# Graph network layers over sorted edges, with edge MLPs and node updates

A Trainium2 kernel in raw Bass, and a series of changes to it. Each change is traced through the code, then its result is given.

The kernel ranks 50,176 padded edges, writes sorted edge records, and then runs gathers, segment sums, MLPs and layer norms over 392 tiles of 128 edges, mostly taken in groups of 7. Each phase opens a block. Depending on the phase, the sync queue loads tiles, the Pool issues indirect gathers and scatters, TensorE multiplies by selection matrices, and the Vector and Scalar engines do the arithmetic. Most buffers are doubled or quadrupled, and explicit semaphores count single steps or 16 per DMA; `turns` runs the first trip with a Python integer and the rest in a loop. A `carry` row passes partial sums from one 128-edge tile to the next through `s_row0` and `s_carry`. Phase semaphores come from two alternating sets, and `clear_previous` clears the set that the phase before used.

## The inputs

The reference program's inputs, by name, type and shape:

~~~text
x: float32 [100000, 64]
src: int32 [50000]
dst: int32 [50000]
edge_attr_32: float32 [50000, 32]
L1_gnn_W1n: float32 [64, 128]
L1_gnn_b1n: float32 [128]
L1_gnn_W2n: float32 [128, 64]
L1_gnn_b2n: float32 [64]
L1_gnn_W1e: float32 [32, 64]
L1_gnn_b1e: float32 [64]
L1_gnn_W2e: float32 [64, 64]
L1_gnn_b2e: float32 [64]
L1_gnn_res_w: float32 [1]
L1_gnn_dp_scale: float32 [1]
L1_gnn_gamma: float32 [64]
L1_gnn_beta: float32 [64]
~~~

## The kernel

This version passes the check below. Parts that the changes do not touch are left out, as marked.

~~~python
from contextlib import ExitStack
import concourse.bass as bass
from concourse import mybir
F32 = mybir.dt.float32
I32 = mybir.dt.int32
ALU = mybir.AluOpType
ACT = mybir.ActivationFunctionType
AX_X = mybir.AxisListType.X
P = 128
C = 64
CE = 32
N = 100000
E0 = 50000
T = 392
E = T * P
NC = 782
NP = NC * P
PADKEY = NP - 1
G = 7
NG = T // G
GC = G * C
HALF = T // 2
ZROW = E
TROWS = E + P
SKIP = float(1 << 20)
EPS = 1e-5
SLOPE = 0.1
TB = 98
NTB = T // TB
DCH = 17
NDC = NC // DCH
DW = 8 + C
assert NG % 2 == 0 and NDC % 2 == 0 and NTB * TB == T and NDC * DCH == NC
class Phase:
# ... lines 35 to 38 left out
    def sem(self, name):
        mine = self.sets[self.n % 2]
        if name not in mine:
            mine[name] = self.ctx.enter_context(self.nc.semaphore(f"{name}_{self.n % 2}"))
        return mine[name]
    def landed(self, name, total):
        if name not in self.kept:
            self.kept[name] = Landed(self.ctx.enter_context(self.nc.semaphore(name)))
        return self.kept[name].next(total)
    def clear_previous(self, sp):
        if self.n:
            for s in self.sets[1 - self.n % 2].values():
                sp.sem_clear(s)
class Landed:
    def __init__(self, sem):
        self.sem, self.at, self.end = sem, 0, 0
    def next(self, total):
        self.at, self.end = self.end, self.end + total
        return self
def wait_apart(eng, passed, *waits):
    for sem, value in waits:
        eng.wait_ge(sem, value)
    eng.sem_inc(passed, 1)
class Chain:
    def __init__(self, eng, sem, base=0):
        self.eng, self.sem, self.base, self.n = eng, sem, base, 0
    def do(self, ins):
        ins.then_inc(self.sem, 1)
        self.n += 1
    def wait(self):
        self.eng.wait_ge(self.sem, self.base + self.n)
def turns(eng, n, body):
    body(0)
    with eng.Fori(1, n) as i:
        body(i)
def later(i):
    return not isinstance(i, int) or i > 0
def reused(i, b, n):
    return later(i) or b >= n
def bcast(ap, n):
    return ap.unsqueeze(2).to_broadcast([ap.shape[0], ap.shape[1], n])
def program(nc, x, src, dst, attr_t, w1n, b1n, w2n, b2n, w1e, b1e, w2e, b2e, res_w, dp_scale, gamma, beta, out):
    with ExitStack() as ctx:
        def sb(name, shape, dt=F32):
            return ctx.enter_context(nc.sbuf_tensor(name, shape, dt))
        def psum(name, shape):
            return ctx.enter_context(nc.psum_tensor(name, shape, F32))
        def dram(name, shape):
            return nc.dram_tensor(name, shape, F32).ap()
# ... lines 88 to 115 left out
        TS = T + 2 * G
# ... lines 117 to 123 left out
        WORK = 14600
# ... lines 125 to 166 left out
        def keys():
# ... lines 168 to 173 left out
            with nc.Block() as block:
# ... lines 175 to 197 left out
                def _(pool):
                    nc.gpsimd.memset(zeros[:], 0.0).then_inc(s_zero, 1)
                    nc.gpsimd.memset(ident[:], 0.0).then_inc(s_const, 1)
                    for m in (tri, strict, lower, upper, ones_row):
                        nc.gpsimd.memset(m[:], 1.0).then_inc(s_const, 1)
                    pool.wait_ge(s_const, 6)
                    for m, op, fill in ((ident, ALU.not_equal, 1.0), (tri, ALU.is_ge, 0.0), (strict, ALU.is_gt, 0.0)):
                        nc.gpsimd.affine_select(out=m[:], in_=m[:], compare_op=op, fill=fill, base=0,
                                                pattern=[[1, P]], channel_multiplier=-1).then_inc(s_const, 1)
                    nc.gpsimd.affine_select(out=upper[:], in_=upper[:], compare_op=ALU.is_gt, fill=0.0, base=0,
                                            pattern=[[1, P]], channel_multiplier=-1).then_inc(s_const, 1)
                    nc.gpsimd.affine_select(out=lower[:], in_=lower[:], compare_op=ALU.is_gt, fill=0.0, base=0,
                                            pattern=[[-1, P]], channel_multiplier=1).then_inc(s_const, 1)
                    pool.wait_ge(s_const, 11)
                @block.vector
                def _(dve):
                    dve.wait_ge(s_in, 32)
                    for a in range(2):
                        nc.vector.tensor_copy(rowf[:, a, :], raw[:, a, :]).then_inc(s_conv, 1)
                    for a in range(2):
                        dve.wait_ge(s_turn, NTB * (a + 1))
                        nc.vector.tensor_copy(key[:, a, :], bank[a][:, 0:T]).then_inc(s_col, 1)
                    dve.wait_ge(s_col, 2)
                @block.tensor
                def _(pe):
                    pe.wait_ge(s_conv, 2)
                    pe.wait_ge(s_const, 11)
                    for a in range(2):
                        for b in range(NTB):
                            nc.tensor.transpose(bank[a][:, b * TB:(b + 1) * TB], rowf[:, a, b * P:(b + 1) * P],
                                                ident[0:TB, 0:TB]).then_inc(s_turn, 1)
        def ranks():
# ... lines 230 to 247 left out
            with nc.Block() as block:
                @block.sync
                def _(sp):
                    ph.clear_previous(sp)
                    def load(i, b):
                        if later(i):
                            sp.wait_ge(s_pair, i * 16 + 8 * b - 8)
                        for a in range(2):
                            for h in range(2):
                                sp.dma_start(kr[:, b, 2 * a + h, :],
                                             keyrow[a].rearrange("(h s e) -> h s e", h=2, e=P)
                                             [h, bass.ds(i * 2 + b, 1), :].to_broadcast([P, P])
                                             ).then_inc(s_row[b], 16)
                    def both(i):
                        load(i, 0)
                        load(i, 1)
                    turns(sp, HALF // 2, both)
                @block.scalar
                def _(act):
                    z = z0.rearrange("(p c) d -> p (c d)", p=P)
                    for k in range(C):
                        act.dma_start(z[:, k * NC:(k + 1) * NC], zeros[:]).then_inc(s_clear, 16)
                    act.wait_ge(s_clear, 16 * C)
                @block.gpsimd
                def _(pool):
                    with pool.Fori(0, HALF // 2) as i:
                        for b in range(2):
                            wait_apart(pool, ph.sem("passed_pool"), (s_gidx, i * 2 + b + 1))
                            for j in range(4):
                                wait_apart(pool, ph.sem("passed_pool"), (put_out[j].sem, i * 32 + 16 * b))
                                nc.gpsimd.indirect_dma_start(
                                    got[:, b, j:j + 1], None, count[j],
                                    bass.IndirectOffsetOnAxis(ap=gidx[:, b, j:j + 1], axis=0)).then_inc(got_in[j].sem, 16)
                            for j in range(4):
                                wait_apart(pool, ph.sem("passed_pool"), (s_new[j], i * 2 + b + 1), (s_sidx, i * 2 + b + 1))
                                nc.gpsimd.indirect_dma_start(
                                    count[j], bass.IndirectOffsetOnAxis(ap=sidx[:, b, j:j + 1], axis=0),
                                    val[:, b, j:j + 1], None, bounds_check=NP - 1, oob_is_err=False
                                ).then_inc(put_out[j].sem, 16)
                    for j in range(4):
                        pool.wait_ge(put_out[j].sem, 16 * HALF)
                @block.vector
                def _(dve):
                    def pairs(s, uses, b, first):
                        dve.wait_ge(s_row[b], uses * 64)
                        col = bass.ds(s, 1)
                        for j in range(4):
                            a, h = j // 2, j % 2
# ... lines 296 to 300 left out
                        if not first:
                            for j in range(4):
                                dve.wait_ge(put_out[j].sem, s * 16 - 16)
                        nc.vector.tensor_scalar(four(gidx[:, b, :]), keyc[:, :, :, col], 1.0, None, ALU.mult).then_inc(s_gidx, 1)
                        nc.vector.tensor_scalar(four(last[:, b, :]), afterc[:, :, :, col], 1.0, SKIP, ALU.min,
                                                ALU.mult).then_inc(s_last, 1)
                        dve.wait_ge(s_last, s + 1)
                        nc.vector.tensor_tensor(four(sidx[:, b, :]), four(last[:, b, :]), keyc[:, :, :, col],
                                                ALU.add).then_inc(s_sidx, 1)
                    def update(s, b):
                        col = bass.ds(s, 1)
                        for j in range(4):
                            dve.wait_ge(got_in[j].sem, s * 16 + 16)
                            nc.vector.scalar_tensor_tensor(
                                val[:, b, j:j + 1], got[:, b, j:j + 1], 1.0, rankc[:, j // 2, j % 2, col],
                                ALU.add, ALU.add).then_inc(s_new[j], 1)
                        dve.wait_ge(s_new[3], s + 1)
                        nc.vector.tensor_tensor(rankc[:, :, :, col], rankc[:, :, :, col], four(got[:, b, :]),
                                                ALU.add).then_inc(s_rank, 1)
# ... lines 320 to 327 left out
                    update(HALF - 1, 1)
                    dve.wait_ge(s_rank, HALF)
        def edge_mlp():
            ph.next()
# ... lines 332 to 346 left out
                def _(sp):
                    ph.clear_previous(sp)
                    sp.dma_start(w1, w1e).then_inc(s_w, 16)
                    sp.dma_start(w2, w2e).then_inc(s_w, 16)
                    sp.dma_start(b1, b1e.unsqueeze(1)).then_inc(s_w, 16)
                    sp.dma_start(b2, b2e.unsqueeze(0)).then_inc(s_w, 16)
                    def load(i):
                        for b in range(2):
                            g = i * 2 + b
                            if later(i):
                                sp.wait_ge(s_z, g - 1)
                            sp.dma_start(at[b], attr_t[:, bass.ds(g * (G * P), G * P)]).then_inc(s_in[b], 16)
                    turns(sp, NG // 2, load)
# ... lines 360 to 382 left out
                def _(act):
                    act.wait_ge(s_w, 64)
                    def bias(i):
                        for b in range(2):
                            act.wait_ge(s_z, i * 2 + b + 1)
                            if later(i):
                                act.wait_ge(s_hid, i * 2 + b - 1)
                            for h in range(2):
                                ins = nc.scalar.activation(z[b][:, h, :], bank[2 * b + h][0:C, 0:GC], ACT.Identity,
                                                           bias=b1)
                            ins.then_inc(s_act, 1)
                    turns(act, NG // 2, bias)
                @block.vector
                def _(dve):
                    def both(i):
                        for b in range(2):
                            dve.wait_ge(s_act, i * 2 + b + 1)
                            if later(i):
                                dve.wait_ge(s_mm, i * 2 + b - 1)
                            zf = z[b].rearrange("p h e -> p (h e)")
                            nc.vector.scalar_tensor_tensor(hid[b], zf, SLOPE, zf, ALU.mult, ALU.max).then_inc(s_hid, 1)
                        for b in range(2):
                            dve.wait_ge(s_mm, i * 2 + b + 1)
                            if later(i):
                                dve.wait_ge(stored[b].sem, i * 16)
                            nc.vector.tensor_scalar(ft[b].rearrange("p k d -> p (k d)"), bank[4 + b][:, 0:GC],
                                                    dp_col[:], None, ALU.mult).then_inc(s_out, 1)
                    turns(dve, NG // 2, both)
                @block.gpsimd
                def _(pool):
                    with pool.Fori(0, NG // 2) as i:
                        for b in range(2):
                            pool.wait_ge(s_out, i * 2 + b + 1)
                            pool.dma_start(e_view[i * 2 + b], ft[b]).then_inc(stored[b].sem, 16)
                    for b in range(2):
                        pool.wait_ge(stored[b].sem, 16 * (NG // 2))
        def offsets():
# ... lines 420 to 426 left out
            with nc.Block() as block:
                @block.sync
                def _(sp):
                    ph.clear_previous(sp)
                    for j in range(4):
                        sp.dma_start(cnt[:, j, :], count[j].rearrange("(p c) o -> p (c o)", p=P)).then_inc(s_in, 16)
                    sp.wait_ge(s_dve, 18)
                    sp.dma_start(node_tab.rearrange("(p c) f -> p c f", p=P), tab).then_inc(s_out, 16)
                    sp.wait_ge(s_out, 16)
                @block.tensor
                def _(pe):
                    pe.wait_ge(s_dve, 12)
                    nc.tensor.matmul(bank[0][:, 0:2], strict[:], scan[1][:, :, NC - 1], start=True, stop=True
                                     ).then_inc(s_pe, 1)
# ... lines 441 to 470 left out
        def records():
# ... lines 472 to 485 left out
            with nc.Block() as block:
                @block.sync
                def _(sp):
                    ph.clear_previous(sp)
                    def load(i):
                        for b in range(2):
                            if later(i):
                                sp.wait_ge(put_out[b].sem, i * (16 * 2 * G))
                            sp.dma_start(drec[b][:, :, 8:DW], e_view[i * 2 + b]).then_inc(s_feat[b], 16)
                    turns(sp, NG // 2, load)
                @block.gpsimd
                def _(pool):
                    def both(i):
                        for b in range(2):
                            wait_apart(pool, ph.sem("passed_pool"), (s_stage, i * 2 + b + 1),
                                       *([(s_ready, i * 2 + b - 1)] if later(i) else []))
                            for a in range(2):
                                for k in range(G):
                                    nc.gpsimd.indirect_dma_start(
                                        got[b][:, a, k, :], None, node_tab,
                                        bass.IndirectOffsetOnAxis(ap=gidx[b][:, a, k:k + 1], axis=0)
                                    ).then_inc(got_in[b].sem, 16)
                        for b in range(2):
                            wait_apart(pool, ph.sem("passed_pool"), (s_feat[b], i * 16 + 16), (s_ready, i * 2 + b + 1))
                            for k in range(G):
                                nc.gpsimd.indirect_dma_start(
                                    s_rec, bass.IndirectOffsetOnAxis(ap=pidx[b][:, 0, k:k + 1], axis=0),
                                    srec[b][:, k, :], None).then_inc(put_out[b].sem, 16)
                                nc.gpsimd.indirect_dma_start(
                                    d_rec, bass.IndirectOffsetOnAxis(ap=pidx[b][:, 1, k:k + 1], axis=0),
                                    drec[b][:, k, :], None).then_inc(put_out[b].sem, 16)
                    turns(pool, NG // 2, both)
                    for b in range(2):
                        pool.wait_ge(put_out[b].sem, 16 * 2 * G * (NG // 2))
                @block.vector
                def _(dve):
                    def stage(g, b):
                        nc.vector.tensor_scalar(gidx[b], key[:, :, bass.ds(g * G, G)], 1.0, None, ALU.mult).then_inc(s_stage, 1)
                    def group(i, b, half, n0, again):
                        c = Chain(dve, s_dve, n0)
                        g = i * 2 + b
                        cols = bass.ds(g * G, G)
                        dve.wait_ge(got_in[b].sem, i * (16 * 2 * G) + 16 * 2 * G)
                        if again:
                            stage(g + 2, b)
                        if later(i):
                            dve.wait_ge(put_out[b].sem, i * (16 * 2 * G))
                        for a, rec in ((0, srec[b]), (1, drec[b])):
                            own = got[b][:, a, :, 3 * a:3 * a + 3]
# ... lines 535 to 562 left out
                            else:
                                row.then_inc(s_ready, 1)
                        return c.n
                    for b in range(2):
# ... lines 567 to 572 left out
                    mid = NG // 4
                    def both(half, i0):
                        def body(i):
                            for b in range(2):
                                n0 = (i - i0) * (2 * per[half]) + (mid * 2 * per[0] if half else 0) + b * per[half]
                                n = group(i, b, half, n0, True)
                                assert n == per[half], n
                        return body
# ... lines 581 to 600 left out
                def _(sp):
                    ph.clear_previous(sp)
                    for m, r in zip(meta, (s_rec, d_rec)):
                        sp.dma_start(m[:, :, 0:5], r[:, 0:5].rearrange("(t p) f -> p t f", p=P)).then_inc(s_in, 16)
                    sp.wait_ge(s_rows, 2 * NTB)
                    for a in range(2):
                        sp.dma_start(skey[a].rearrange("(b p e) -> p b e", b=NTB, p=TB),
                                     rows[:, a, :].rearrange("p (b e) -> p b e", b=NTB)).then_inc(s_put, 16)
                    sp.wait_ge(s_put, 32)
                    sp.wait_ge(s_z, 1)
                    for a in range(2):
                        v = skey[a].rearrange("(t e) -> e t", e=P)
                        sp.dma_start(ends[:, 0, a, :], v[0:1, :], allow_slow_non_contiguous=True).then_inc(s_ft, 16)
                        sp.dma_start(ends[:, 1, a, 1:T], v[P - 1:P, 0:T - 1], allow_slow_non_contiguous=True).then_inc(s_ft, 16)
                @block.tensor
                def _(pe):
                    pe.wait_ge(s_dve, 2)
                    for a in range(2):
                        for b in range(NTB):
                            nc.tensor.transpose(bank[4 * a + b][0:TB, 0:P], skey_col[:, a, b * TB:(b + 1) * TB],
                                                ident[:]).then_inc(s_turn, 1)
# ... lines 622 to 654 left out
        def hop(a, source, idx, norm=False, fresh=False, to_table=None, to_nodes=None):
            ph.next()
            NB = 4
# ... lines 658 to 674 left out
            sums = [bank[b][:, 0:GC] for b in range(2)]
            def groups(eng, body):
                def turn(i):
                    for b in range(NB):
                        body(i, b, i * NB + b)
                turns(eng, NG // NB, turn)
            with nc.Block() as block:
                @block.sync
                def _(sp):
                    ph.clear_previous(sp)
                    def load(i, b, g):
                        if reused(i, b, 2):
                            sp.wait_ge(s_sel, g - 1)
                        load_keys(sp, a, g, kr[b % 2], s_kr[b % 2])
                    groups(sp, load)
                @block.scalar
                def _(act):
                    if to_table is not None:
                        view = to_table[0:E, :].rearrange("(g k p) d -> g p k d", k=G, p=P)
                        with act.Fori(0, NG // 2) as i:
                            for b in range(2):
                                if norm:
                                    root(act, st, G, roots, i * 2 + b)
                                act.wait_ge(s_tab, i * 2 + b + 1)
                                act.dma_start(view[i * 2 + b], tb[b]).then_inc(s_st[b], 16)
                        for b in range(2):
                            act.wait_ge(s_st[b], 16 * (NG // 2))
                @block.gpsimd
                def _(pool):
                    def scatter(g, b):
                        wait_apart(pool, ph.sem("passed_pool"), (s_scat, g + 1))
                        for k in range(G):
                            nc.gpsimd.indirect_dma_start(
                                to_nodes, bass.IndirectOffsetOnAxis(ap=sidx[b][:, k:k + 1], axis=0),
                                tb[b][:, k, :], None, bounds_check=NP - 1, oob_is_err=False).then_inc(put_out[b].sem, 16)
                    def gather(i, b, g):
                        wait_apart(pool, ph.sem("passed_pool"), (s_stage, g + 1), *([(s_sum, g - (NB - 1))] if later(i) else []))
                        for k in range(G):
                            nc.gpsimd.indirect_dma_start(
                                got[b][:, k, :], None, source,
                                bass.IndirectOffsetOnAxis(ap=gidx[b][:, k:k + 1], axis=0)).then_inc(got_in[b].sem, 16)
                        if to_nodes is not None and (later(i) or b):
                            scatter(g - 1, (b - 1) % 2)
                    groups(pool, gather)
                    if to_nodes is not None:
                        scatter(NG - 1, (NG - 1) % 2)
                        for b in range(2):
                            pool.wait_ge(put_out[b].sem, put_out[b].end)
                @block.tensor
                def _(pe):
                    def sum_group(i, b, g):
                        pe.wait_ge(s_sel, g + 1)
                        if reused(i, b, 2):
                            pe.wait_ge(s_acc, g - 1)
                        for k in range(G):
                            pe.wait_ge(s_row0, g * G + k + 1)
                            row = got[b][:, k, :]
                            nc.tensor.matmul(carry, sel[b % 2][:, k, P - 1:P], row, start=True, stop=True
                                             ).then_inc(s_carry, 1)
                            mm = nc.tensor.matmul(sums[b % 2][:, k * C:(k + 1) * C], sel[b % 2][:, k, :], row,
                                                  start=True, stop=True)
                        mm.then_inc(s_sum, 1)
                    groups(pe, sum_group)
                @block.vector
                def _(dve):
                    PER = 1 + (7 if norm else 0)
                    def stage(g, b):
                        nc.vector.tensor_scalar(gidx[b], idx[:, bass.ds(g * G, G)], 1.0, None, ALU.mult).then_inc(s_stage, 1)
                    def group(i, b, g):
                        b2, cols = b % 2, bass.ds(g * G, G)
                        c = Chain(dve, s_dve, g * PER)
                        dve.wait_ge(s_kr[b2], (i * 2 + b // 2) * 16 + 16)
                        if reused(i, b, 2):
                            dve.wait_ge(s_sum, g - 1)
                        select(c, a, g, kr[b2], sel[b2], s_sel)
                        dve.wait_ge(got_in[b].sem, i * (16 * G) + (got_in[b].at + 16 * G))
                        stage(g + 2, (b + 2) % NB)
                        if norm:
                            layernorm(c, got[b], xc, sq, st, G, roots, g, dst_=got[b])
                        assert c.n == PER, c.n
                        for k in range(G):
                            t = g * G + k
                            dve.wait_ge(s_carry, t)
                            nc.vector.scalar_tensor_tensor(
                                got[b][0:1, k, :], carry, first_same[0:1, a, bass.ds(t, 1)], got[b][0:1, k, :],
                                ALU.mult, ALU.add).then_inc(s_row0, 1)
                        dve.wait_ge(s_sum, g + 1)
                        ps = sums[b2].rearrange("p (k d) -> p k d", k=G)
                        if to_table is not None:
                            if reused(i, b, 2):
                                dve.wait_ge(s_st[b2], (i * 2 + b // 2) * 16)
                            nc.vector.tensor_tensor(tb[b2], ps, bcast(rdeg[:, a, cols], C), ALU.mult
# ... lines 767 to 771 left out
                        if to_nodes is not None:
                            if reused(i, b, 2):
                                dve.wait_ge(put_out[b2].sem, (i * 2 + b // 2) * (16 * G) + put_out[b2].at)
                            dve.wait_ge(s_acc, g + 1)
                            nc.vector.tensor_scalar(sidx[b2], scat_idx[:, a, cols], 1.0, None, ALU.mult).then_inc(s_zero, 1)
                            nc.vector.tensor_tensor(tb[b2], acc[:, cols, :], bcast(rdeg[:, a, cols], C), ALU.mult
                                                    ).then_inc(s_scat, 1)
                    nc.vector.memset(carry, 0.0).then_inc(s_zero, 1)
                    dve.wait_ge(s_zero, 1)
# ... lines 781 to 793 left out
        def nodes_after_first():
# ... lines 795 to 804 left out
            PER = 9
            with nc.Block() as block:
                @block.sync
                def _(sp):
                    ph.clear_previous(sp)
                    def load(i):
                        for b in range(2):
                            if later(i):
                                sp.wait_ge(s_out[b], i * 16)
                            sp.dma_start(cur[b], vx[i * 2 + b]).then_inc(s_in[b], 16)
                            sp.dma_start(zz[b], vz[i * 2 + b]).then_inc(s_in[b], 16)
                    turns(sp, NDC // 2, load)
                @block.vector
                def _(dve):
                    with dve.Fori(0, NDC // 2) as i:
                        for b in range(2):
                            c = Chain(dve, s_dve, i * (2 * PER) + b * PER)
                            dve.wait_ge(s_in[b], i * 32 + 32)
                            light_update(c, cur[b], h, zz[b], xc, sq, st, roots, i * 2 + b)
                            assert c.n == PER
                            dve.sem_inc(s_done, 1)
                @block.scalar
                def _(act):
                    with act.Fori(0, NDC // 2) as i:
                        for b in range(2):
                            root(act, st, DCH, roots, i * 2 + b)
                            act.wait_ge(s_done, i * 2 + b + 1)
                            act.dma_start(v1[i * 2 + b], cur[b]).then_inc(s_out[b], 16)
                    for b in range(2):
                        act.wait_ge(s_out[b], 16 * (NDC // 2))
        def nodes_alone():
# ... lines 836 to 845 left out
            PER = 7 + 7 + 3 + 8 + 8
            with nc.Block() as block:
                @block.sync
                def _(sp):
                    ph.clear_previous(sp)
                    def load(i):
                        for b in range(2):
                            if later(i):
                                sp.wait_ge(s_out[b], i * 16)
                            sp.dma_start(cur[b], v1[i * 2 + b]).then_inc(s_in[b], 16)
                    turns(sp, NDC // 2, load)
# ... lines 857 to 876 left out
                def _(act):
                    with act.Fori(0, NDC // 2) as i:
                        for b in range(2):
                            for r in range(4):
                                root(act, st, DCH, roots, i * 8 + b * 4 + r)
                            act.wait_ge(s_done, i * 2 + b + 1)
                            act.dma_start(vo[i * 2 + b], cur[b]).then_inc(s_out[b], 16)
                    for b in range(2):
                        act.wait_ge(s_out[b], 16 * (NDC // 2))
        def mlp_layer():
            ph.next()
# ... lines 888 to 913 left out
            oview = xd.rearrange("(g k p) f -> g p k f", k=G, p=P)
            def pair(eng, body):
                def turn(i):
                    for b in range(2):
                        body(i, b, i * 2 + b)
                turns(eng, NG // 2, turn)
            with nc.Block() as block:
                @block.sync
                def _(sp):
                    ph.clear_previous(sp)
                    sp.dma_start(w1, w1n).then_inc(s_w, 16)
                    sp.dma_start(w2, w2n).then_inc(s_w, 16)
                    sp.dma_start(b1, b1n.unsqueeze(1)).then_inc(s_w, 16)
                    sp.dma_start(b2, b2n.unsqueeze(0)).then_inc(s_w, 16)
                    def load(i, b, g):
                        if later(i):
                            sp.wait_ge(s_sel, g - 1)
                            sp.wait_ge(s_msg, g - 1)
                        load_keys(sp, 1, g, kr[b], s_kr[b])
                        sp.dma_start(fe[b], fview[g][:, :, 8:DW]).then_inc(s_fe[b], 16)
                    pair(sp, load)
                @block.gpsimd
                def _(pool):
                    def gather(i, b, g):
                        wait_apart(pool, ph.sem("passed_pool"), (s_stage, g + 1), *([(s_out, g - 1)] if later(i) else []))
                        for r in range(2):
                            for k in range(G):
                                nc.gpsimd.indirect_dma_start(
                                    got[b][:, r, k, :], None, x1,
                                    bass.IndirectOffsetOnAxis(ap=gidx[b][:, r, k:k + 1], axis=0)
                                ).then_inc(got_in[b].sem, 16)
                    pair(pool, gather)
                @block.tensor
                def _(pe):
                    pe.wait_ge(s_w, 64)
                    def products(i, b, g):
                        wait_apart(pe, ph.sem("passed_pe"), (s_h, g + 1), *([(s_ht, g)] if reused(i, b, 1) else []))
                        for k in range(G):
                            for_bank = bank[k // 4][0:C, (k % 4) * P:(k % 4 + 1) * P]
                            mm = nc.tensor.transpose(for_bank, h[:, k, :], ident[:])
                        mm.then_inc(s_turn, 1)
                        pe.wait_ge(s_ht, g + 1)
                        if reused(i, b, 1):
                            pe.wait_ge(s_zb, g)
                        for r in range(2):
                            mm = nc.tensor.matmul(bank[2 + r][:, 0:GC], w1, ht[:, r, :], start=True, stop=True)
                        mm.then_inc(s_z, 1)
                        pe.wait_ge(s_hid, g + 1)
                        if reused(i, b, 1):
                            pe.wait_ge(s_msg, g)
                        for k in range(G):
                            t = xt[:, k * C:(k + 1) * C]
                            nc.tensor.matmul(t, hid[:, k * P:(k + 1) * P], w2, start=True, stop=False)
                            mm = nc.tensor.matmul(t, ones_row[:], b2, start=False, stop=True)
                        mm.then_inc(s_xt, 1)
                        pe.wait_ge(s_sel, g + 1)
                        if reused(i, b, 1):
                            pe.wait_ge(s_out, g)
                        for k in range(G):
                            pe.wait_ge(s_row0, g * G + k + 1)
                            nc.tensor.matmul(carry, sel[b][:, k, P - 1:P], msg[b][:, k, :], start=True, stop=True
                                             ).then_inc(s_carry, 1)
                            mm = nc.tensor.matmul(sums[:, k * C:(k + 1) * C], sel[b][:, k, :], msg[b][:, k, :],
                                                  start=True, stop=True)
                        mm.then_inc(s_sum, 1)
                    pair(pe, products)
                @block.scalar
                def _(act):
                    act.wait_ge(s_w, 64)
                    def copies(i, b, g):
# ... lines 984 to 988 left out
                        nc.scalar.activation(flat[:, 0:4 * P], bank[0][0:C, :], ACT.Copy)
                        nc.scalar.activation(flat[:, 4 * P:G * P], bank[1][0:C, 0:3 * P], ACT.Copy).then_inc(s_ht, 1)
                        if reused(i, b, 1):
                            root(act, st, G, roots, g * 3 - 1)
# ... lines 993 to 998 left out
                        if reused(i, b, 1):
                            root(act, st, G, roots, g * 3)
                            act.wait_ge(s_out, g)
                            act.dma_start(oview[g - 1], o[(b - 1) % 2]).then_inc(s_st[(b - 1) % 2], 16)
                    pair(act, copies)
                    for r in range(2):
                        root(act, st, G, roots, 3 * NG - 2 + r)
                    act.wait_ge(s_out, NG)
                    act.dma_start(oview[NG - 1], o[1]).then_inc(s_st[1], 16)
                    for b in range(2):
                        act.wait_ge(s_st[b], 16 * (NG // 2))
                @block.vector
                def _(dve):
                    dve.wait_ge(s_w, 64)
                    def stage(g, b):
                        cols = bass.ds(g * G, G)
                        nc.vector.tensor_scalar(gidx[b][:, 0, :], src_idx[:, cols], 1.0, None, ALU.mult).then_inc(s_zero, 1)
                        nc.vector.tensor_scalar(gidx[b][:, 1, :], dst_idx[:, cols], 1.0, None, ALU.mult).then_inc(s_stage, 1)
                    def front(i, b, g, n0):
                        k = g * 3 - 2 if reused(i, b, 1) else 0
                        c = Chain(dve, s_dve, n0)
                        dve.wait_ge(s_kr[b], i * 16 + 16)
                        if later(i):
                            dve.wait_ge(s_sum, g - 1)
                        select(c, 1, g, kr[b], sel[b], s_sel)
                        dve.wait_ge(got_in[b].sem, i * (32 * G) + 32 * G)
                        if reused(i, b, 1):
                            dve.wait_ge(s_turn, g)
# ... lines 1027 to 1029 left out
                    def back(i, b, g, n0, last):
# ... lines 1031 to 1035 left out
                        layernorm(c, got[b][:, 1], xc, sq, st, G, roots, k, dst_=o[b])
                        dve.wait_ge(s_sum, g + 1)
                        c.do(nc.vector.scalar_tensor_tensor(o[b], ps, res_col[:], o[b], ALU.mult, ALU.add))
                        c.wait()
# ... lines 1040 to 1044 left out
                        if not last:
                            stage(g + 2, b)
                        nc.vector.tensor_tensor(o[b], o[b], got[b][:, 1], ALU.add).then_inc(s_out, 1)
                        return c.n
                    def middle(i, b, g):
# ... lines 1050 to 1052 left out
                        zf = zb.rearrange("p r e -> p (r e)")
                        nc.vector.scalar_tensor_tensor(hid, zf, SLOPE, zf, ALU.mult, ALU.max).then_inc(s_hid, 1)
                        dve.wait_ge(s_xt, g + 1)
                        dve.wait_ge(s_fe[b], i * 16 + 16)
                        nc.vector.tensor_tensor(msg[b], xt[:, 0:GC].rearrange("p (k d) -> p k d", k=G), fe[b], ALU.mult
                                                ).then_inc(s_msg, 1)
                        dve.wait_ge(s_msg, g + 1)
                        for k in range(G):
                            t = g * G + k
                            dve.wait_ge(s_carry, t)
                            nc.vector.scalar_tensor_tensor(
                                msg[b][0:1, k, :], carry, first_same[0:1, 1, bass.ds(t, 1)], msg[b][0:1, k, :],
                                ALU.mult, ALU.add).then_inc(s_row0, 1)
                    nc.vector.memset(carry, 0.0).then_inc(s_zero, 1)
                    dve.wait_ge(s_zero, 1)
                    stage(0, 0)
                    stage(1, 1)
                    F, B = 1 + 7, 7 + 1 + 7 + 2
                    assert front(0, 0, 0, 0) == F
# ... lines 1072 to 1084 left out
                    back(i - 1, 1, NG - 1, i * (2 * (F + B)) - B, True)
                    dve.wait_ge(s_out, NG)
        DG = 2 * G
        ND = T // DG
        def between(update, final):
# ... lines 1090 to 1103 left out
            s_st = [ph.landed(f"b_put{b}", stores * (ND // 2)).sem if final else ph.sem(f"b_st{b}") for b in range(2)]
            def pair(eng, body):
                def turn(i):
                    for b in range(2):
                        body(i, b, i * 2 + b)
                turns(eng, ND // 2, turn)
            with nc.Block() as block:
                @block.sync
                def _(sp):
                    ph.clear_previous(sp)
                    def load(i, b, g):
                        if later(i):
                            sp.wait_ge(s_st[b], i * stores)
                            sp.wait_ge(s_done, g - 1)
                        sp.dma_start(cur[b], vx[g]).then_inc(s_in[b], 16)
                    pair(sp, load)
                @block.vector
                def _(dve):
                    dve.wait_ge(s_cols, 1)
                    nc.vector.reciprocal(sqd, isq).then_inc(s_cols, 1)
                    nc.vector.tensor_scalar(qsq, isq, 0.25, None, ALU.mult).then_inc(s_cols, 1)
                    dve.wait_ge(s_cols, 3)
                    def group(i, b, g):
                        c = Chain(dve, s_dve, g * per)
                        cols = bass.ds(g * DG, DG)
                        dve.wait_ge(s_in[b], i * 16 + 16)
                        if later(i):
                            dve.wait_ge(s_st[b], i * stores)
                        if final and reused(i, b, 1):
                            dve.wait_ge(s_done, g)
                        if update:
                            c.do(nc.vector.tensor_tensor(h, acc[:, cols, :], bcast(qsq[:, cols], C), ALU.mult))
                            if final:
                                c.do(nc.vector.tensor_scalar(sidx[b], scat_idx[:, 1, cols], 1.0, None, ALU.mult))
                                c.wait()
                                nc.vector.tensor_tensor(cur[b], cur[b], h, ALU.add).then_inc(s_done, 1)
                                assert c.n == per
                                return
                            c.wait()
# ... lines 1143 to 1149 left out
                        assert c.n == per, c.n
                    pair(dve, group)
                if final:
                    @block.scalar
                    def _(act):
                        nc.scalar.activation(isq, rdeg[:, 1, :], ACT.Sqrt).then_inc(s_cols, 1)
                    @block.gpsimd
                    def _(pool):
                        def scatter(i, b, g):
                            wait_apart(pool, ph.sem("passed_pool"), (s_done, g + 1))
                            for k in range(DG):
                                nc.gpsimd.indirect_dma_start(
                                    out, bass.IndirectOffsetOnAxis(ap=sidx[b][:, k:k + 1], axis=0),
                                    cur[b][:, k, :], None, bounds_check=NP - 1, oob_is_err=False).then_inc(s_st[b], 16)
                        pair(pool, scatter)
                        for b in range(2):
                            pool.wait_ge(s_st[b], stores * (ND // 2))
                else:
                    @block.scalar
                    def _(act):
                        nc.scalar.activation(isq, rdeg[:, 1, :], ACT.Sqrt).then_inc(s_cols, 1)
                        def store(i, b, g):
                            root(act, st, DG, roots, g)
                            act.wait_ge(s_done, g + 1)
                            act.dma_start(vt[g], y[b]).then_inc(s_st[b], 16)
                            if update:
                                act.dma_start(vx[g], cur[b]).then_inc(s_st[b], 16)
                        pair(act, store)
                        for b in range(2):
                            act.wait_ge(s_st[b], stores * (ND // 2))
# ... lines 1180 to 1197 left out
def kernel(x, src, dst, edge_attr_32, L1_gnn_W1n, L1_gnn_b1n, L1_gnn_W2n, L1_gnn_b2n, L1_gnn_W1e, L1_gnn_b1e,
# ... lines 1199 to 1216 left out
    args = [nc.dram_tensor(n, a.shape, mybir.dt.from_np(a.dtype), kind="ExternalInput").ap() for n, a in arrays.items()]
    args.append(nc.dram_tensor("nodes_out", (NP, C), F32, kind="ExternalOutput").ap())
# ... lines 1219 to 1222 left out
~~~

## The check

Each version is built for the chip and then run in the instruction-level simulator with its race detector on. The run must end, and the outputs must be finite and agree with the reference within bounds. A version can fail by a data race (a PSUM bank conflict among them), a semaphore race, a deadlock, NaN or inf, wrong values, a read of memory that it has not written, or a refusal by the build. The simulator fills memory that was never written with NaN and refuses most reads of bytes that still belong to an earlier tile.

## Change 1, to the kernel above

~~~diff
--- before.py
+++ after.py
@@ -497,7 +497,7 @@
                 def _(pool):
                     def both(i):
                         for b in range(2):
-                            wait_apart(pool, ph.sem("passed_pool"), (s_stage, i * 2 + b + 1),
+                            wait_apart(pool, s_stage, (s_stage, i * 2 + b + 1),
                                        *([(s_ready, i * 2 + b - 1)] if later(i) else []))
                             for a in range(2):
                                 for k in range(G):
~~~

In `records`, the Pool's wait before the node gathers now ends by incrementing `s_stage`, which `stage` on the Vector engine also increments, instead of `passed_pool`. Two things are to be checked: whether `s_stage` reaching `i * 2 + b + 1` still means that `gidx[b]` has been staged for that group, and whether increments of `s_stage` from two engines leave every wait on it well ordered.

`stage` writes `gidx[b]` with one `tensor_scalar` that adds 1 to `s_stage`. In trip 0 the Pool at `b` = 0 waits for 1, which only the Vector engine can have supplied. `eng.sem_inc(passed, 1)` then raises the same `s_stage`, so the count can be 2 with only group 0 staged. At `b` = 1 the wait is for 0 * 2 + 1 + 1 = 2 and passes at once. `later(0)` is false, so `s_ready` is not waited on either. The Pool issues 14 gathers that read `gidx[1]`, and nothing orders them after the `tensor_scalar` that writes it.

With two engines adding, the count no longer says how many groups are staged: after n Pool waits it runs n ahead of the Vector engine. From trip 1 on the list also holds `(s_ready, i * 2 + b - 1)`, and a finished group has run `stage(g + 2, b)`, so those gathers are still ordered. The gathers of group 1 have no such second wait, and their index read races with the Vector write.

Verdict: it fails with a data race.

Result: the version failed with a data race.

~~~text
RaceCondition: Single-core race (core 0)
READ(work) without proper synchronization with prior op WRITE(work) which is DVE instruction #3286, but this READ is only synchronized with DVE instructions through #3285.
Prior Instruction I-1415 : DVE TensorScalarPtr out=[dt.int32@work_set+14:[[14600, 128], [1, 14]]] in=[dt.float32@key_set+7:[[784, 128], [392, 2], [1, 7]], 1] op0=AluOpType.mult reverse0=False op1=AluOpType.bypass reverse1=False apply_transpose=False is_tensor_scalar_addr=False is_scalar_tensor_tensor=False is_tensor_tensor_scan=False negate_second_output=False  update:S[d_stage_0]++1
[cut]
~~~

## Change 2, to the kernel above

~~~diff
--- before.py
+++ after.py
@@ -754,7 +754,8 @@
                         assert c.n == PER, c.n
                         for k in range(G):
                             t = g * G + k
-                            dve.wait_ge(s_carry, t)
+                            if reused(i, b, 1) or k:
+                                dve.wait_ge(s_carry, t)
                             nc.vector.scalar_tensor_tensor(
                                 got[b][0:1, k, :], carry, first_same[0:1, a, bass.ds(t, 1)], got[b][0:1, k, :],
                                 ALU.mult, ALU.add).then_inc(s_row0, 1)
@@ -1059,7 +1060,8 @@
                         dve.wait_ge(s_msg, g + 1)
                         for k in range(G):
                             t = g * G + k
-                            dve.wait_ge(s_carry, t)
+                            if reused(i, b, 1) or k:
+                                dve.wait_ge(s_carry, t)
                             nc.vector.scalar_tensor_tensor(
                                 msg[b][0:1, k, :], carry, first_same[0:1, 1, bass.ds(t, 1)], msg[b][0:1, k, :],
                                 ALU.mult, ALU.add).then_inc(s_row0, 1)
~~~

In `hop` and `mlp_layer`, the Vector engine's wait on `s_carry` is skipped for `k` equal to 0 in the first group. Two things are to be checked: whether the skipped waits are only those whose value `t` is 0, and whether the first `scalar_tensor_tensor` remains ordered after the memset of `carry` and the writes of `got[b]` or `msg[b]`.

`reused(i, b, 1)` is false only when `i` is the Python integer 0 and `b` is 0, since `later` is true for a loop register and for any positive integer. In `hop`, `turns` passes that integer to its first body alone, giving `g` = 0 * 4 + 0. In `middle` the same pair waits for `s_fe[0]` to reach 16, the first load, which is group 0. With `k` = 0 the skipped value is `t` = 0 * 7 + 0 = 0. A count is never below 0, so that wait never held anything. Every `t` from 1 to 391 is still waited for.

`nc.vector.memset(carry, 0.0).then_inc(s_zero, 1)` is followed by `dve.wait_ge(s_zero, 1)` ahead of every group. In `hop` the wait on `got_in[b].sem` asks for 16 * 7 = 112 past `.at`, so all seven gathers have landed in `got[b]`. In `middle`, `dve.wait_ge(s_msg, g + 1)` follows the product that writes `msg[b]`. TensorE writes `carry` for tile 0 only once `s_row0` reaches 1, which this first update supplies. None of these orders uses `s_carry`, and where `norm` is set the layer norm's write of `got[b]` had no order from a wait for 0 either.

Verdict: it passes the check.

Result: the version passed the check.

## Change 3, to the kernel above

~~~diff
--- before.py
+++ after.py
@@ -55,10 +55,10 @@
     def next(self, total):
         self.at, self.end = self.end, self.end + total
         return self
-def wait_apart(eng, passed, *waits):
+def wait_apart(eng, known, *waits):
+    eng.wait_ge(known, 1)
     for sem, value in waits:
         eng.wait_ge(sem, value)
-    eng.sem_inc(passed, 1)
 class Chain:
     def __init__(self, eng, sem, base=0):
         self.eng, self.sem, self.base, self.n = eng, sem, base, 0
@@ -272,14 +272,14 @@
                 def _(pool):
                     with pool.Fori(0, HALF // 2) as i:
                         for b in range(2):
-                            wait_apart(pool, ph.sem("passed_pool"), (s_gidx, i * 2 + b + 1))
+                            wait_apart(pool, s_gidx, (s_gidx, i * 2 + b + 1))
                             for j in range(4):
-                                wait_apart(pool, ph.sem("passed_pool"), (put_out[j].sem, i * 32 + 16 * b))
+                                wait_apart(pool, s_gidx, (put_out[j].sem, i * 32 + 16 * b))
                                 nc.gpsimd.indirect_dma_start(
                                     got[:, b, j:j + 1], None, count[j],
                                     bass.IndirectOffsetOnAxis(ap=gidx[:, b, j:j + 1], axis=0)).then_inc(got_in[j].sem, 16)
                             for j in range(4):
-                                wait_apart(pool, ph.sem("passed_pool"), (s_new[j], i * 2 + b + 1), (s_sidx, i * 2 + b + 1))
+                                wait_apart(pool, s_new[j], (s_new[j], i * 2 + b + 1), (s_sidx, i * 2 + b + 1))
                                 nc.gpsimd.indirect_dma_start(
                                     count[j], bass.IndirectOffsetOnAxis(ap=sidx[:, b, j:j + 1], axis=0),
                                     val[:, b, j:j + 1], None, bounds_check=NP - 1, oob_is_err=False
@@ -497,7 +497,7 @@
                 def _(pool):
                     def both(i):
                         for b in range(2):
-                            wait_apart(pool, ph.sem("passed_pool"), (s_stage, i * 2 + b + 1),
+                            wait_apart(pool, s_stage, (s_stage, i * 2 + b + 1),
                                        *([(s_ready, i * 2 + b - 1)] if later(i) else []))
                             for a in range(2):
                                 for k in range(G):
@@ -506,7 +506,7 @@
                                         bass.IndirectOffsetOnAxis(ap=gidx[b][:, a, k:k + 1], axis=0)
                                     ).then_inc(got_in[b].sem, 16)
                         for b in range(2):
-                            wait_apart(pool, ph.sem("passed_pool"), (s_feat[b], i * 16 + 16), (s_ready, i * 2 + b + 1))
+                            wait_apart(pool, s_ready, (s_feat[b], i * 16 + 16), (s_ready, i * 2 + b + 1))
                             for k in range(G):
                                 nc.gpsimd.indirect_dma_start(
                                     s_rec, bass.IndirectOffsetOnAxis(ap=pidx[b][:, 0, k:k + 1], axis=0),
@@ -702,13 +702,13 @@
                 @block.gpsimd
                 def _(pool):
                     def scatter(g, b):
-                        wait_apart(pool, ph.sem("passed_pool"), (s_scat, g + 1))
+                        wait_apart(pool, s_stage, (s_scat, g + 1))
                         for k in range(G):
                             nc.gpsimd.indirect_dma_start(
                                 to_nodes, bass.IndirectOffsetOnAxis(ap=sidx[b][:, k:k + 1], axis=0),
                                 tb[b][:, k, :], None, bounds_check=NP - 1, oob_is_err=False).then_inc(put_out[b].sem, 16)
                     def gather(i, b, g):
-                        wait_apart(pool, ph.sem("passed_pool"), (s_stage, g + 1), *([(s_sum, g - (NB - 1))] if later(i) else []))
+                        wait_apart(pool, s_stage, (s_stage, g + 1), *([(s_sum, g - (NB - 1))] if later(i) else []))
                         for k in range(G):
                             nc.gpsimd.indirect_dma_start(
                                 got[b][:, k, :], None, source,
@@ -935,7 +935,7 @@
                 @block.gpsimd
                 def _(pool):
                     def gather(i, b, g):
-                        wait_apart(pool, ph.sem("passed_pool"), (s_stage, g + 1), *([(s_out, g - 1)] if later(i) else []))
+                        wait_apart(pool, s_stage, (s_stage, g + 1), *([(s_out, g - 1)] if later(i) else []))
                         for r in range(2):
                             for k in range(G):
                                 nc.gpsimd.indirect_dma_start(
@@ -947,7 +947,7 @@
                 def _(pe):
                     pe.wait_ge(s_w, 64)
                     def products(i, b, g):
-                        wait_apart(pe, ph.sem("passed_pe"), (s_h, g + 1), *([(s_ht, g)] if reused(i, b, 1) else []))
+                        wait_apart(pe, s_h, (s_h, g + 1), *([(s_ht, g)] if reused(i, b, 1) else []))
                         for k in range(G):
                             for_bank = bank[k // 4][0:C, (k % 4) * P:(k % 4 + 1) * P]
                             mm = nc.tensor.transpose(for_bank, h[:, k, :], ident[:])
@@ -1156,7 +1156,7 @@
                     @block.gpsimd
                     def _(pool):
                         def scatter(i, b, g):
-                            wait_apart(pool, ph.sem("passed_pool"), (s_done, g + 1))
+                            wait_apart(pool, s_done, (s_done, g + 1))
                             for k in range(DG):
                                 nc.gpsimd.indirect_dma_start(
                                     out, bass.IndirectOffsetOnAxis(ap=sidx[b][:, k:k + 1], axis=0),
~~~

`wait_apart` no longer increments a semaphore after its waits but first waits for a named semaphore to reach 1, and every call passes such a semaphore. Two things are to be checked: whether the listed waits still hold back the indirect DMA or transpose that follows with no increment between, and whether each `known` semaphore reaches 1 without depending on the engine waiting for it.

`wait_apart` puts one `eng.wait_ge` per listed pair into the stream of the engine that issues the next operation. The Trainium skill's DMA page says a wait is done by the issuing sequencer before dispatch, so the Pool reaches `indirect_dma_start` only once the last listed count is met. On TensorE the waits likewise stand before the transposes in its own stream. The removed `sem_inc` came after all the waits, and no printed line waits on `passed_pool` or `passed_pe`, so the listed waits hold as they stand.

Ten calls name a `known` semaphore. In eight it is also in the list with a target of at least 1, so waiting for 1 asks nothing more. The `put_out` call names `s_gidx`, and the Pool has already passed `(s_gidx, i * 2 + b + 1)` in that step. The scatter of `hop` names `s_stage`, and every scatter comes after a `gather` that has passed `(s_stage, g + 1)`. For `s_new[j]`, the printed waits of the Vector engine need from the Pool only gathers issued earlier in the step and scatters of earlier steps. No call waits on its own later work.

Verdict: it passes the check.

Result: the version passed the check.

## Change 4, to the kernel above

~~~diff
--- before.py
+++ after.py
@@ -702,7 +702,7 @@
                 @block.gpsimd
                 def _(pool):
                     def scatter(g, b):
-                        wait_apart(pool, ph.sem("passed_pool"), (s_scat, g + 1))
+                        wait_apart(pool, s_stage, (s_scat, g + 1))
                         for k in range(G):
                             nc.gpsimd.indirect_dma_start(
                                 to_nodes, bass.IndirectOffsetOnAxis(ap=sidx[b][:, k:k + 1], axis=0),
~~~

In `hop`, the Pool's wait before each scatter now ends by incrementing `s_stage`, which `stage` on the Vector engine also increments, instead of `passed_pool`. Two things are to be checked: whether increments of `s_stage` from two engines leave every wait on it well ordered, and whether each `gather` still starts only after `gidx[b]` has been staged for its group.

The printed wait on `s_stage` is the one in `gather`, for `g + 1`. `scatter(g - 1, ...)` runs at the end of `gather` for group g, so when `gather` g waits, the Pool has added nothing for g = 0 and 1, and g - 1 for later groups. For groups 0 and 1 the count is the Vector engine's alone, and 1 and 2 mean staged groups. From group 2 on, the Pool's increments could meet the target early, so that wait by itself proves less; the Pool has, however, already passed `(s_scat, g - 1)` inside `scatter(g - 2, ...)`.

`s_scat` gains 1 at the end of each `group` on the Vector engine. Group g - 2 calls its `stage(g + 2, (b + 2) % NB)`, which stages group g, before its seven `scalar_tensor_tensor` updates and the operation that raises `s_scat`. The Trainium skill calls the Vector queue strict FIFO, and the operation that raises `s_scat`, for which the Pool has waited, stands behind the `stage` write. `gidx[b]` is therefore complete before each `gather`. Where `to_nodes` is `None`, no scatter runs.

Verdict: it passes the check.

Result: the version passed the check.

## Change 5, to the kernel above

~~~diff
--- before.py
+++ after.py
@@ -506,7 +506,7 @@
                                         bass.IndirectOffsetOnAxis(ap=gidx[b][:, a, k:k + 1], axis=0)
                                     ).then_inc(got_in[b].sem, 16)
                         for b in range(2):
-                            wait_apart(pool, ph.sem("passed_pool"), (s_feat[b], i * 16 + 16), (s_ready, i * 2 + b + 1))
+                            wait_apart(pool, s_ready, (s_feat[b], i * 16 + 16), (s_ready, i * 2 + b + 1))
                             for k in range(G):
                                 nc.gpsimd.indirect_dma_start(
                                     s_rec, bass.IndirectOffsetOnAxis(ap=pidx[b][:, 0, k:k + 1], axis=0),
~~~

In `records`, the Pool's wait before the record scatters now ends by incrementing `s_ready`, which the Vector engine's `group` also increments, instead of `passed_pool`. Two things are to be checked: whether `s_ready` reaching `i * 2 + b + 1` still means that `pidx[b]`, `srec[b]` and `drec[b]` are complete, and whether the gathers' wait on `s_ready` still keeps `got[b]` from being overwritten before it is read.

`group` ends by `row.then_inc(s_ready, 1)`, once its records are written. In trip 0 the Pool at `b` = 0 waits for `s_ready` of 1, which is group 0 finished. `eng.sem_inc(passed, 1)` then adds 1 to the same semaphore, so it can stand at 2 after one finished group. At `b` = 1 the target is 0 * 2 + 1 + 1 = 2, already met, and `(s_feat[1], 16)` covers only the feature columns loaded into `drec[1]`. The Pool issues scatters that read `pidx[1]` and `srec[1]`, while the Vector engine may still be writing them for group 1. No other line orders that read, so it races with the writes of `srec[1]`.

The gathers wait for `i * 2 + b - 1`. At trip 1 with `b` = 1 the target is 2, while the Pool has added 2 itself. Group 1 may then still be reading `got[1]`, because its `stage` call precedes those reads and raises `s_stage` early. That second fault lies in trip 1; the scatters of trip 0 are issued before it and are met first.

Verdict: it fails with a data race.

Result: the version failed with a data race.

~~~text
RaceCondition: Single-core race (core 0)
READ(work) without proper synchronization with prior op WRITE(work) which is DVE instruction #3313, but this READ is only synchronized with DVE instructions through #3311. The current op is SDMA packets on SWDGE queue 0 (qPoolDynamic) engines 0,1,2,3,4,5,6,7,8,9,10,11,12,13,14,15 (#1666 on engine 0).
Prior Instruction I-1455 : DVE TensorScalarPtr out=[dt.float32@work_set+336:[[14600, 128], [8, 7]]] in=[dt.float32@key_set+7:[[784, 128], [1, 7]], 1] op0=AluOpType.mult reverse0=False op1=AluOpType.bypass reverse1=False apply_transpose=False is_tensor_scalar_addr=False is_scalar_tensor_tensor=False is_tensor_tensor_scan=False negate_second_output=False  update:S[d_dve_0]++1
[cut]
~~~

## Change 6, on top of change 3

~~~diff
--- before.py
+++ after.py
@@ -1129,8 +1129,6 @@
                         dve.wait_ge(s_in[b], i * 16 + 16)
                         if later(i):
                             dve.wait_ge(s_st[b], i * stores)
-                        if final and reused(i, b, 1):
-                            dve.wait_ge(s_done, g)
                         if update:
                             c.do(nc.vector.tensor_tensor(h, acc[:, cols, :], bcast(qsq[:, cols], C), ALU.mult))
                             if final:
~~~

In the final `between`, the Vector engine's wait for `s_done` to reach `g` before each group after the first is removed. Two things are to be checked: whether the write of `h` in one group remains ordered after the previous group's add that reads `h`, and whether `cur[b]` and `sidx[b]` are rewritten only after the scatters that read them have landed.

`h` is one buffer for all groups. In the final `between`, each group writes it with `tensor_tensor(h, ...)`, waits on its own `Chain`, and reads it in the add into `cur[b]`, which increments `s_done` rather than `s_dve`. For group 1, `i` is 0 and `b` is 1, so `later(i)` is false and the only wait ahead of its `h` write is `s_in[1]` at 16. That count comes from a load the sync queue issues without waiting on the Vector engine. Nothing in semaphores therefore places group 1's write of `h` after group 0's read of it: a write-after-read race on `h`.

The Trainium skill's VectorE page draws the next operation as issuing after the earlier one has consumed its last input, so a chip may keep this order, though the page adds that an operation that is not held can start earlier; the check's detector demands an ordering by a wait or an explicit drain.

For `cur[b]` and `sidx[b]`, `dve.wait_ge(s_st[b], i * stores)` stays before the rewrite, and the sync queue waits on the same count before each load from trip 1 on. That place keeps its order, but the write of `h` does not.

Verdict: it fails with a data race.

Result: the version failed with a data race.

~~~text
RaceCondition: Single-core race (core 0)
WRITE(work) without proper synchronization with prior op READ(work) which is DVE instruction #16321, but this WRITE is only synchronized with DVE instructions through #16320.
Prior Instruction I-15442 : DVE TensorTensor wait:S[b_dve_0]>=2 out=[dt.float32@work_set:[[14600, 128], [1, 896]]] in=[dt.float32@work_set:[[14600, 128], [1, 896]], dt.float32@work_set+3584:[[14600, 128], [1, 896]]] op=AluOpType.add  update:S[b_done_0]++1
Current Instruction I-15444 : DVE TensorTensor wait:S[b_in1_0]>=16 out=[dt.float32@work_set+3584:[[14600, 128], [1, 896]]] in=[dt.float32@acc_set+896:[[25088, 128], [1, 896]], dt.float32@work_set+7098:[[14600, 128], [1, 14], [0, 64]]] op=AluOpType.mult  update:S[b_dve_0]++1
~~~
